# Filler matmuls on a zeroed operand through the tensor engine's start-up sequence

A Trainium2 kernel in raw Bass, reviewed for correctness before it was run.

## The reference

~~~python
import numpy as np
import jax
import jax.numpy as jnp
def _softmax(x, axis=-1):
    return jax.nn.softmax(x, axis=axis)
def _gelu(x):
    return jax.nn.gelu(x, approximate=True)
def _silu(x):
    return jax.nn.silu(x)
def _sigmoid(x):
    return jax.nn.sigmoid(x)
def _layernorm(x, axis=-1, eps=1e-05):
    m = jnp.mean(x, axis=axis, keepdims=True)
    v = jnp.var(x, axis=axis, keepdims=True)
    return (x - m) / jnp.sqrt(v + eps)
def _scatter_add(tgt, idx, src, axis=0):
    return tgt.at[idx].add(src)
def _segment_sum(src, seg, n):
    return jax.ops.segment_sum(src, seg, n)
kernel_name = 'mk_conv_seq_d2_conv_nhwc512_r4_353f43'
def setup_inputs(seed: int=0):
    np.random.seed(seed)
    _w = jnp.asarray
    def _rec_inputs():
        import jax
        import jax.numpy as jnp
        _gk = jax.random.key(seed)
        x = -0.0003929 + 0.9999 * jax.random.normal(jax.random.fold_in(_gk, 1), (8, 16, 16, 128), jnp.float32)
        return x
    x = _rec_inputs()
    def _L0_conv_setup():
        import jax, jax.numpy as jnp
        import numpy as np
        B, H, W, C = (8, 16, 16, 128)
        G = 32
        EPS = 1e-05
        def group_norm(x, scale, bias):
            b, h, w, c = x.shape
            xg = x.reshape(b, h, w, G, c // G)
            mean = jnp.mean(xg, axis=(1, 2, 4), keepdims=True)
            var = jnp.var(xg, axis=(1, 2, 4), keepdims=True)
            xg = (xg - mean) / jnp.sqrt(var + EPS)
            x = xg.reshape(b, h, w, c)
            return x * scale + bias
        def conv1x1(x, w, b):
            return jnp.einsum('bhwc,cd->bhwd', x, w) + b
        key = jax.random.key(seed)
        ks = jax.random.split(key, 10)
        init = lambda k, shape: jax.random.normal(k, shape, dtype=jnp.float32) * (1.0 / np.sqrt(C))
        return {'x': jax.random.normal(ks[0], (B, H, W, C), dtype=jnp.float32), 'gn_scale': jnp.ones((C,), dtype=jnp.float32), 'gn_bias': jnp.zeros((C,), dtype=jnp.float32), 'wq': init(ks[1], (C, C)), 'bq': jnp.zeros((C,), jnp.float32), 'wk': init(ks[2], (C, C)), 'bk': jnp.zeros((C,), jnp.float32), 'wv': init(ks[3], (C, C)), 'bv': jnp.zeros((C,), jnp.float32), 'wo': init(ks[4], (C, C)), 'bo': jnp.zeros((C,), jnp.float32)}
    _L0_conv_all = _L0_conv_setup()
    _L0_conv_in = {k: v for k, v in _L0_conv_all.items() if k in ('gn_scale', 'gn_bias', 'wq', 'bq', 'wk', 'bk', 'wv', 'bv', 'wo', 'bo')}
    del _L0_conv_all
    def _L1_conv_setup():
        import jax, jax.numpy as jnp
        import numpy as np
        N, H, W, C, HEADS = (8, 16, 16, 128, 8)
        HD = C // HEADS
        key = jax.random.key(seed)
        ks = jax.random.split(key, 5)
        x = jax.random.normal(ks[0], (N, H, W, C), dtype=jnp.float32)
        w_qkv = jax.random.normal(ks[1], (C, 3 * C), dtype=jnp.float32) / np.sqrt(C)
        b_qkv = jnp.zeros((3 * C,), dtype=jnp.float32)
        w_out = jax.random.normal(ks[2], (C, C), dtype=jnp.float32) / np.sqrt(C)
        b_out = jnp.zeros((C,), dtype=jnp.float32)
        gamma = jnp.ones((1, 1, 1, C), dtype=jnp.float32)
        beta = jnp.zeros((1, 1, 1, C), dtype=jnp.float32)
        return {'x': x, 'w_qkv': w_qkv, 'b_qkv': b_qkv, 'w_out': w_out, 'b_out': b_out, 'gamma': gamma, 'beta': beta}
    _L1_conv_all = _L1_conv_setup()
    _L1_conv_in = {k: v for k, v in _L1_conv_all.items() if k in ('w_qkv', 'b_qkv', 'w_out', 'b_out', 'gamma', 'beta')}
    del _L1_conv_all
    return {'x': x, 'L0_conv_gn_scale': _L0_conv_in['gn_scale'], 'L0_conv_gn_bias': _L0_conv_in['gn_bias'], 'L0_conv_wq': _L0_conv_in['wq'], 'L0_conv_bq': _L0_conv_in['bq'], 'L0_conv_wk': _L0_conv_in['wk'], 'L0_conv_bk': _L0_conv_in['bk'], 'L0_conv_wv': _L0_conv_in['wv'], 'L0_conv_bv': _L0_conv_in['bv'], 'L0_conv_wo': _L0_conv_in['wo'], 'L0_conv_bo': _L0_conv_in['bo'], 'L1_conv_w_qkv': _L1_conv_in['w_qkv'], 'L1_conv_b_qkv': _L1_conv_in['b_qkv'], 'L1_conv_w_out': _L1_conv_in['w_out'], 'L1_conv_b_out': _L1_conv_in['b_out'], 'L1_conv_gamma': _L1_conv_in['gamma'], 'L1_conv_beta': _L1_conv_in['beta']}
def reference(x, L0_conv_gn_scale, L0_conv_gn_bias, L0_conv_wq, L0_conv_bq, L0_conv_wk, L0_conv_bk, L0_conv_wv, L0_conv_bv, L0_conv_wo, L0_conv_bo, L1_conv_w_qkv, L1_conv_b_qkv, L1_conv_w_out, L1_conv_b_out, L1_conv_gamma, L1_conv_beta):
    import jax
    import jax.numpy as jnp
    def _L0_conv_ref(x, gn_scale, gn_bias, wq, bq, wk, bk, wv, bv, wo, bo):
        import jax, jax.numpy as jnp
        import numpy as np
        B, H, W, C = (8, 16, 16, 128)
        G = 32
        EPS = 1e-05
        def group_norm(x, scale, bias):
            b, h, w, c = x.shape
            xg = x.reshape(b, h, w, G, c // G)
            mean = jnp.mean(xg, axis=(1, 2, 4), keepdims=True)
            var = jnp.var(xg, axis=(1, 2, 4), keepdims=True)
            xg = (xg - mean) / jnp.sqrt(var + EPS)
            x = xg.reshape(b, h, w, c)
            return x * scale + bias
        def conv1x1(x, w, b):
            return jnp.einsum('bhwc,cd->bhwd', x, w) + b
        h = group_norm(x, gn_scale, gn_bias)
        q = conv1x1(h, wq, bq)
        k = conv1x1(h, wk, bk)
        v = conv1x1(h, wv, bv)
        b, hh, ww, c = h.shape
        n = hh * ww
        q = q.reshape(b, n, c)
        k = k.reshape(b, n, c)
        v = v.reshape(b, n, c)
        scores = jnp.einsum('bqc,bkc->bqk', q, k) * c ** (-0.5)
        attn = jax.nn.softmax(scores, axis=-1)
        out = jnp.einsum('bqk,bkc->bqc', attn, v).reshape(b, hh, ww, c)
        out = conv1x1(out, wo, bo)
        return out + x
    def _L1_conv_ref(x, w_qkv, b_qkv, w_out, b_out, gamma, beta):
        import jax, jax.numpy as jnp
        import numpy as np
        N, H, W, C, HEADS = (8, 16, 16, 128, 8)
        HD = C // HEADS
        n, h, w, c = x.shape
        heads, hd = (HEADS, c // HEADS)
        L = h * w
        identity = x
        qkv = jnp.einsum('nhwc,cd->nhwd', x, w_qkv) + b_qkv
        qkv = qkv.reshape(n, h, w, 3, heads, hd).transpose(3, 0, 4, 1, 2, 5)
        q, k, v = (qkv[0], qkv[1], qkv[2])
        q = q.reshape(n, heads, L, hd)
        k = k.reshape(n, heads, L, hd)
        v = v.reshape(n, heads, L, hd)
        q = jax.nn.softmax(q, axis=-1)
        k = jax.nn.softmax(k, axis=-2)
        context = jnp.einsum('nelk,neld->nekd', k, v)
        out = jnp.einsum('nekd,nelk->neld', context, q)
        out = out.reshape(n, heads, h, w, hd).transpose(0, 2, 3, 1, 4).reshape(n, h, w, c)
        out = jnp.einsum('nhwc,cd->nhwd', out, w_out) + b_out
        out = out * jax.nn.sigmoid(gamma) + beta
        return identity + out
    def _gn(v, G=32, eps=1e-05):
        B_, H_, W_, C_ = v.shape
        g = v.reshape(B_, H_, W_, G, C_ // G)
        m = jnp.mean(g, axis=(1, 2, 4), keepdims=True)
        s = jnp.var(g, axis=(1, 2, 4), keepdims=True)
        return ((g - m) / jnp.sqrt(s + eps)).reshape(v.shape)
    def _ln_c(v, eps=1e-06):
        m = jnp.mean(v, axis=-1, keepdims=True)
        s = jnp.var(v, axis=-1, keepdims=True)
        return (v - m) / jnp.sqrt(s + eps)
    def _ln_t(v, eps=1e-05):
        m = jnp.mean(v, axis=-1, keepdims=True)
        s = jnp.var(v, axis=-1, keepdims=True)
        return (v - m) / jnp.sqrt(s + eps)
    def _to_tokens(v):
        B_, H_, W_, C_ = v.shape
        return v.reshape(B_, H_ * W_, C_)
    def _from_tokens(t, like):
        return t.reshape(like.shape)
    x = _L0_conv_ref(x, L0_conv_gn_scale, L0_conv_gn_bias, L0_conv_wq, L0_conv_bq, L0_conv_wk, L0_conv_bk, L0_conv_wv, L0_conv_bv, L0_conv_wo, L0_conv_bo)
    x = _L1_conv_ref(x, L1_conv_w_qkv, L1_conv_b_qkv, L1_conv_w_out, L1_conv_b_out, L1_conv_gamma, L1_conv_beta)
    return x
_drawn_inputs = setup_inputs
def setup_inputs(seed=0):
    import zlib
    import numpy as np
    out = dict(_drawn_inputs(seed))
    spreads = {'L0_conv_gn_scale': (1.0, 0.2),
     'L0_conv_gn_bias': (0.0, 0.1),
     'L0_conv_bq': (0.0, 0.605),
     'L0_conv_bk': (0.0, 0.8),
     'L0_conv_bv': (0.0, 0.1),
     'L0_conv_bo': (0.0, 0.1),
     'L1_conv_b_qkv': (0.0, 0.1),
     'L1_conv_b_out': (0.0, 0.1),
     'L1_conv_gamma': (1.0, 0.6),
     'L1_conv_beta': (0.0, 0.1)}
    factors = {}
    for name, (base, spread) in spreads.items():
        noise = np.random.default_rng([zlib.crc32(name.encode()), seed]).standard_normal(out[name].shape)
        drawn = base * np.exp(spread * noise) if base else spread * noise
        out[name] = jnp.asarray(drawn.astype(out[name].dtype))
    for name, factor in factors.items():
        out[name] = (out[name] * factor).astype(out[name].dtype)
    return out
~~~

## The kernel before

This version passed the check below.

Parts that the change does not touch are left out, as marked.

~~~python
from contextlib import ExitStack
import concourse.bass as bass
from concourse import mybir
F32 = mybir.dt.float32
F32R = mybir.dt.float32r
ALU = mybir.AluOpType
ACT = mybir.ActivationFunctionType
AX_X = mybir.AxisListType.X
GROUPS = 32
HEADS = 8
EPS = 1e-05
def build(nc, x, gn_scale, gn_bias, wq, bq, wk, bk, wv, bv, wo, bo, w_qkv, b_qkv, w_out, b_out, gamma, beta, out):
    B, H, W, C = x.shape
    L = H * W
    P = 128
    J = L // P
    HD = C // HEADS
    GC = C // GROUPS
    SCALE = float(C) ** -0.5
    X_LOADS = [(0, 2), (2, 4), (4, 6), (6, 8)]
    STAT_SETS = [(0, 2), (2, 8)]
    assert C == P and J == 2 and B == 8
    x_d = x.rearrange("b h w c -> b (h w) c").rearrange("b (p j) c -> b p (j c)", j=J)
    y_d = out.rearrange("b h w c -> b (h w) c").rearrange("b (p j) c -> b p (j c)", j=J)
    with ExitStack() as ctx:
        def sb(name, shape, dt=F32):
            return ctx.enter_context(nc.sbuf_tensor(name, shape, dt))
        def ps(name, shape):
            return ctx.enter_context(nc.psum_tensor(name, shape, F32))
        def sem(name):
            return ctx.enter_context(nc.semaphore(name))
        ident = sb("ident", [P, P])
        group_neg = sb("group_neg", [P, P])
        head_mask = sb("head_mask", [P, P])
        wq_s, wk_s, wv_s, wo_s = (sb(n, [P, C]) for n in ("wq_s", "wk_s", "wv_s", "wo_s"))
        w1 = sb("w1", [P, 3, C])
        w1_hi = sb("w1_hi", [P, 3, C], F32R)
        w1_lo = sb("w1_lo", [P, 3, C], F32R)
        wout_s = sb("wout_s", [P, C])
        wout_sig = sb("wout_sig", [P, C])
        VECS = 11
        GNS, GNB, BQ, BV, BO, BQ1, BK1, BV1, BOUT, GAMMA, BETA = range(VECS)
        EARLY = BQ + 1
        vec_rows = sb("vec_rows", [VECS, C])
        turned = sb("turned", [P, 3 * C])
        wqT, wkT, wvT = (turned[:, n * C:(n + 1) * C] for n in range(3))
        vec = sb("vec", [P, VECS])
        ones = sb("ones", [P, P])
        bo_diag, bq1_diag, sig_diag, yb_diag = (sb(n, [P, C]) for n in ("bo_diag", "bq1_diag", "sig_diag", "yb_diag"))
        bq1_b = sb("bq1_b", [P, C])
        a_hi = sb("a_hi", [P, C], F32R)
        a_lo = sb("a_lo", [P, C], F32R)
        a_bias = sb("a_bias", [P, 1])
        wvo = sb("wvo", [P, C])
        bvb = sb("bvb", [P, C])
        bv1b = sb("bv1b", [P, C])
        val_bias = sb("val_bias", [P, C])
        y_bias = sb("y_bias", [P, C])
        sig_e, sig_d, sig, yb_t, yb_u = (sb(n, [P, 1]) for n in ("sig_e", "sig_d", "sig", "yb_t", "yb_u"))
        neg_half = sb("neg_half", [P, B])
        table_load = sb("table_load", [P, 1])
        def row(v, a=1):
            return v.rearrange("(a c) -> a c", a=a)
        LATE_VECTORS = [(BV, row(bv)), (BO, row(bo)), (BQ1, row(b_qkv, 3)), (BOUT, row(b_out)),
                        (GAMMA, gamma.rearrange("a b c d -> (a b c) d")), (BETA, beta.rearrange("a b c d -> (a b c) d"))]
        x_all = sb("x_all", [P, B, J * C])
        xT_all = sb("xT_all", [P, B, L])
        x1b_all = sb("x1b_all", [P, B, J * C])
        y_all = sb("y_all", [P, B, J * C])
        stats = sb("stats", [P, B, 6])
        mv = sb("mv", [P, B, 2])
        dev = sb("dev", [P, B])
        dev2 = sb("dev2", [P, B])
        var_t = sb("var_t", [P, B])
        var_g = sb("var_g", [P, B])
        rstd = sb("rstd", [P, B])
        gn_a = sb("gn_a", [P, B])
        neg_mean = sb("neg_mean", [P, B])
        gn_ba = sb("gn_ba", [P, B])
        gn_b = sb("gn_b", [P, B])
        hT = sb("hT", [P, L])
        hT_hi = sb("hT_hi", [P, L], F32R)
        hT_lo = sb("hT_lo", [P, L], F32R)
        uT_hi = sb("uT_hi", [P, L], F32R)
        uT_lo = sb("uT_lo", [P, L], F32R)
        vals = sb("vals", [P, J, C + 1])
        neg_smax = sb("neg_smax", [P, J])
        probs = sb("probs", [P, J, L])
        probsT = sb("probsT", [P, J, L])
        inv_sum = sb("inv_sum", [P, J])
        x1 = sb("x1", [P, J * C])
        x1T_hi = sb("x1T_hi", [P, L], F32R)
        x1T_lo = sb("x1T_lo", [P, L], F32R)
        neg_kmax = sb("neg_kmax", [P, 1])
        kT_exp = sb("kT_exp", [P, L])
        k_sum = sb("k_sum", [P, 1])
        k_inv = sb("k_inv", [P, 1])
        k_exp = sb("k_exp", [P, J * C])
        v1 = sb("v1", [P, J, C])
        q_b = sb("q_b", [P, J, C])
        q_max = sb("q_max", [P, J * HEADS])
        q_sh = sb("q_sh", [P, J * C])
        q_exp = sb("q_exp", [P, J * C])
        q_sum = sb("q_sum", [P, J * HEADS])
        q_inv = sb("q_inv", [P, J * HEADS])
        q_sm = sb("q_sm", [P, J * C])
        qT = sb("qT", [P, L])
        ctxT = sb("ctxT", [P, C])
        m_s = sb("m_s", [P, C])
        b_u = ps("b_u", [P, 512])
        b_val = ps("b_val", [P, 512])
        b_s = ps("b_s", [P, 512])
        b_att = ps("b_att", [P, 512])
        b_k = ps("b_k", [P, 512])
        b_qv = ps("b_qv", [P, 512])
        b_q = ps("b_q", [P, 512])
        b_y = ps("b_y", [P, 512])
        u_ps = b_u[:, 0:L]
        val_ps = b_val[:, 0:J * C].rearrange("p (j c) -> p j c", j=J)
        s_ps = b_s[:, :].rearrange("p (j l) -> p j l", j=J)
        att_ps = b_att[:, 0:J * (C + 1)].rearrange("p (j c) -> p j c", j=J)
        x1T_ps, kT_ps, k_ps = b_k[:, 0:L], b_k[:, L:2 * L], b_k[:, 0:L]
        qv_ps = b_qv[:, :].rearrange("p (j a c) -> p j a c", j=J, a=2)
        qT_ps = b_q[:, 0:L]
        ctx_ps, m_ps, y_ps = b_y[:, 0:C], b_y[:, C:2 * C], b_y[:, 2 * C:2 * C + J * C]
        XT_BANKS = [b_y, b_q, b_qv, b_k]
        xT_ps = [b[:, 0:L] for b in XT_BANKS]
        wT_ps, vecT_ps, a_ps, fold_ps, rows_ps = b_s, b_att, b_u, b_val, b_q
        val_bias_ps = b_att[:, C:2 * C]
        stat_ps = [b_val, b_y]
        x_in = [sem(f"x_in{n}") for n in range(len(X_LOADS))]
        qk_in, vo_in, w1_in, wout_in, vec_in, gn_in = (
            sem(n) for n in ("qk_in", "vo_in", "w1_in", "wout_in", "vec_in", "gn_in"))
        ones_ready = sem("ones_ready")
        zero_set, pool_set, ident_ready, group_ready, heads_ready, pow_ready = (
            sem(n) for n in ("zero_set", "pool_set", "ident_ready", "group_ready", "heads_ready", "pow_ready"))
        xT_done, stats_done, xT_copied = sem("xT_done"), sem("stats_done"), sem("xT_copied")
        wT_done, wT_copied, vecT_done, vec_ready = sem("wT_done"), sem("wT_copied"), sem("vecT_done"), sem("vec_ready")
        dve_own, pool_own = sem("dve_own"), sem("pool_own")
        stat_free, mean_copied, vecT_free, sig_ready = (
            sem(n) for n in ("stat_free", "mean_copied", "vecT_free", "sig_ready"))
        gnT_done, scales_ready, w1_hi_ready, val_bias_done, val_bias_ready = (
            sem(n) for n in ("gnT_done", "scales_ready", "w1_hi_ready", "val_bias_done", "val_bias_ready"))
        mv_ready, mean_done, dev_ready, var_done, var_ready = (
            sem(n) for n in ("mv_ready", "mean_done", "dev_ready", "var_done", "var_ready"))
        a_done, a_hi_ready, a_lo_ready, diag_ready, fold_done, fold_ready, w1_split = (
            sem(n) for n in ("a_done", "a_hi_ready", "a_lo_ready", "diag_ready", "fold_done", "fold_ready", "w1_split"))
        sig_exp, sig_diag_ready, sig_rows, wout_ready, y_rows_done, rows_ready = (
            sem(n) for n in ("sig_exp", "sig_diag_ready", "sig_rows", "wout_ready", "y_rows_done", "rows_ready"))
        h_ready, h_hi_ready, h_lo_ready = sem("h_ready"), sem("h_hi_ready"), sem("h_lo_ready")
        u_done, u_hi_ready, u_lo_ready = sem("u_done"), sem("u_hi_ready"), sem("u_lo_ready")
        val_done, val_ready = sem("val_done"), sem("val_ready")
        s_done, smax_ready, probs_ready = sem("s_done"), sem("smax_ready"), sem("probs_ready")
        pT_done, pT_ready, att_done = sem("pT_done"), sem("pT_ready"), sem("att_done")
        inv_ready, x1_ready, x1b_ready = sem("inv_ready"), sem("x1_ready"), sem("x1b_ready")
        x1T_done, x1T_hi_ready, x1T_lo_ready = sem("x1T_done"), sem("x1T_hi_ready"), sem("x1T_lo_ready")
        kT_done, kmax_ready, kexp_ready = sem("kT_done"), sem("kmax_ready"), sem("kexp_ready")
        kinv_ready, k_done, k_ready = sem("kinv_ready"), sem("k_done"), sem("k_ready")
        qv_done, v_ready, qb_ready, qmax_ready = sem("qv_done"), sem("v_ready"), sem("qb_ready"), sem("qmax_ready")
        qsh_ready, qexp_ready, qsum_ready, qinv_ready, q_ready = (
            sem(n) for n in ("qsh_ready", "qexp_ready", "qsum_ready", "qinv_ready", "q_ready"))
        qT_done, qT_ready, ctx_done, ctx_ready = sem("qT_done"), sem("qT_ready"), sem("ctx_done"), sem("ctx_ready")
        m_done, m_ready, y_done, y_ready = sem("m_done"), sem("m_ready"), sem("y_done"), sem("y_ready")
        stored = sem("stored")
        def active(b):
            return not isinstance(b, int) or 0 <= b < B
        def ready(eng, signal, b):
            eng.wait_ge(signal, b + 1)
        def freed(eng, signal, b):
            if not isinstance(b, int) or b > 0:
                eng.wait_ge(signal, b)
        def at(b, n):
            return isinstance(b, int) and b == n
        DEPTH = 4
        def pipeline(eng, step):
            for i in range(DEPTH + 1):
                step(i)
            with eng.Fori(DEPTH + 1, B) as i:
                step(i)
            for i in range(B, B + DEPTH):
                step(i)
        own_count = {}
        def own(eng, signal, ins):
            own_count[signal.name] = own_count.get(signal.name, 0) + 1
            ins.then_inc(signal, 1)
            eng.wait_ge(signal, own_count[signal.name])
        block = ctx.enter_context(nc.Block())
        @block.sync
        def _(sp):
            def load_x(n):
                a, b = X_LOADS[n]
                sp.dma_start(x_all[:, a:b, :], x_d[a:b].rearrange("b p f -> p b f")).then_inc(x_in[n], 16)
            def load_vec(r, v, signal):
                sp.dma_start(vec_rows[r:r + v.shape[0], :], v).then_inc(signal, 16)
            load_x(0)
            sp.dma_start(wq_s[:, :], wq).then_inc(qk_in, 16)
            sp.dma_start(wk_s[:, :], wk).then_inc(qk_in, 16)
            load_x(1)
            for r, v in ((GNS, gn_scale), (GNB, gn_bias), (BQ, bq)):
                load_vec(r, row(v), gn_in)
            load_x(2)
            sp.dma_start(wv_s[:, :], wv).then_inc(vo_in, 16)
            sp.dma_start(wo_s[:, :], wo).then_inc(vo_in, 16)
            for r, v in LATE_VECTORS:
                load_vec(r, v, vec_in)
            load_x(3)
            sp.dma_start(w1[:, :, :], w_qkv.rearrange("k (a c) -> k a c", a=3)).then_inc(w1_in, 16)
            sp.dma_start(wout_s[:, :], w_out).then_inc(wout_in, 16)
            with sp.Fori(0, B) as b:
                ready(sp, y_ready, b)
                sp.dma_start(y_d[b], y_all[:, b, :]).then_inc(stored, 16)
            sp.wait_ge(stored, 16 * B)
        @block.gpsimd
        def _(pool):
            pool.memset(ident[:, :], 0.0).then_inc(zero_set, 1)
            pool.wait_ge(zero_set, 1)
            pool.affine_select(out=ident[:, :], in_=ident[:, :], compare_op=ALU.not_equal, fill=1.0, base=0,
                               pattern=[[-1, P]], channel_multiplier=1).then_inc(ident_ready, 1)
            pool.memset(neg_half[:, :], -0.5)
            pool.memset(group_neg[:, :], -1.0 / GC)
            pool.memset(head_mask[:, :], 1.0).then_inc(pool_set, 1)
            n = 1
            for square, side, signal in ((group_neg, GC, group_ready), (head_mask, HD, heads_ready)):
                v = square[:, :].rearrange("p (g s) -> p g s", s=side)
                pool.wait_ge(pool_set, n)
                pool.affine_select(out=v, in_=v, compare_op=ALU.is_ge, fill=0.0, base=0,
                                   pattern=[[-side, C // side], [0, side]],
                                   channel_multiplier=1).then_inc(pool_set, 1)
                n += 1
                pool.wait_ge(pool_set, n)
                pool.affine_select(out=v, in_=v, compare_op=ALU.is_ge, fill=0.0, base=side - 1,
                                   pattern=[[side, C // side], [0, side]],
                                   channel_multiplier=-1).then_inc(signal, 1)
            pool.memset(vals[:, :, C:C + 1], 1.0)
            pool.memset(ones[:, :], 1.0).then_inc(ones_ready, 1)
            def inv_std(n):
                a, b = STAT_SETS[n]
                pool.wait_ge(var_ready, n + 1)
                pool.tensor_tensor(rstd[:, a:b], var_g[:, a:b], neg_half[:, a:b], ALU.pow).then_inc(pow_ready, 1)
            def set_deviations_1():
                a, b = STAT_SETS[1]
                pool.wait_ge(mean_copied, 1)
                pool.wait_ge(mv_ready, b)
# ... lines 244 to 402 left out
            def k_copy(b):
                if active(b):
                    ready(act, k_done, b)
                    freed(act, ctx_done, b)
                    act.activation(k_exp[:, :], k_ps, ACT.Copy).then_inc(k_ready, 1)
            def q_exp_n(b):
                if active(b):
                    ready(act, qsh_ready, b)
                    freed(act, q_ready, b)
                    act.activation(q_exp[:, :], q_sh[:, :], ACT.Exp).then_inc(qexp_ready, 1)
            def m_copy(b):
                if active(b):
                    ready(act, m_done, b)
                    ready(act, kinv_ready, b)
                    freed(act, y_done, b)
                    act.activation(m_s[:, :], m_ps, ACT.Copy, scale=k_inv[:, :]).then_inc(m_ready, 1)
            def qT_copy(b):
                if active(b):
                    ready(act, qT_done, b)
                    freed(act, y_done, b)
                    act.activation(qT[:, :], qT_ps, ACT.Copy).then_inc(qT_ready, 1)
            def step(i):
                h_high(i)
                if at(i, 0):
                    fold_copies()
                x1T_high(i - 2)
                s_exp(i - 1)
                if at(i - 1, 0):
                    var_copies()
                    w1_high()
                pT_copy(i - 1)
                k_exp_t(i - 2)
                m_copy(i - 3)
                u_high(i)
                if at(i, 0):
                    vec_copy()
                    xT_copies(5, B)
                    val_bias_copy()
                    stat_copies()
                if at(i, 1):
                    sigmoid_diagonals()
                qT_copy(i - 3)
                k_copy(i - 2)
                v_copy(i - 2)
                q_exp_n(i - 2)
            pipeline(act, step)
        @block.vector
        def _(dve):
            def channel_stats(b):
                dve.wait_ge(xT_done, b + 1)
                dve.bn_stats(stats[:, b, :], xT_ps[b % len(XT_BANKS)]).then_inc(stats_done, 1)
            def set_means(n):
                a, b = STAT_SETS[n]
                dve.wait_ge(stats_done, b)
                for k in range(a, b):
                    dve.bn_aggr(mv[:, k, :], stats[:, k, :]).then_inc(mv_ready, 1)
            def set_deviations(n):
                a, b = STAT_SETS[n]
                dve.wait_ge(mean_done, n + 1)
                own(dve, dve_own, dve.tensor_tensor(dev[:, a:b], mv[:, a:b, 0], stat_ps[n][:, a:b], ALU.add))
                own(dve, dve_own, dve.tensor_tensor(dev2[:, a:b], dev[:, a:b], dev[:, a:b], ALU.mult))
                dve.tensor_tensor(var_t[:, a:b], dev2[:, a:b], mv[:, a:b, 1], ALU.add).then_inc(dev_ready, 1)
            def set_variances(n):
                a, b = STAT_SETS[n]
                dve.wait_ge(var_done, n + 1)
                dve.tensor_scalar(var_g[:, a:b], stat_ps[n][:, B + a:B + b], -1.0, EPS,
                                  ALU.mult, ALU.add).then_inc(var_ready, 1)
                dve.tensor_copy(neg_mean[:, a:b], stat_ps[n][:, a:b]).then_inc(stat_free, 1)
            def set_scales(n):
                a, b = STAT_SETS[n]
                dve.wait_ge(pow_ready, n + 1)
                own(dve, dve_own, dve.tensor_scalar(gn_a[:, a:b], rstd[:, a:b], vec[:, GNS:GNS + 1], None, ALU.mult))
                own(dve, dve_own, dve.tensor_tensor(gn_ba[:, a:b], neg_mean[:, a:b], gn_a[:, a:b], ALU.mult))
                dve.tensor_scalar(gn_b[:, a:b], gn_ba[:, a:b], vec[:, GNB:GNB + 1], None,
                                  ALU.add).then_inc(scales_ready, 1)
            def more_stats(a, z):
                for b in range(a, z):
                    channel_stats(b)
            more_stats(0, 2)
            set_means(0)
            channel_stats(2)
            set_deviations(0)
            channel_stats(3)
            set_variances(0)
            dve.wait_ge(gnT_done, 1)
            dve.tensor_copy(vec[:, 0:EARLY], vecT_ps[:, 0:EARLY]).then_inc(vecT_free, 1)
            dve.wait_ge(a_hi_ready, 1)
            dve.scalar_tensor_tensor(out=a_lo[:, :], in0=a_ps[:, 0:C], scalar=SCALE, in1=a_hi[:, :].bitcast(F32),
                                     op0=ALU.mult, op1=ALU.subtract).then_inc(a_lo_ready, 1)
            channel_stats(4)
            dve.wait_ge(vecT_free, 1)
            set_scales(0)
            def h_norm(b):
                if active(b):
                    for n, (first, _) in enumerate(STAT_SETS):
                        if at(b, first):
                            dve.wait_ge(scales_ready, n + 1)
                    freed(dve, val_done, b)
                    freed(dve, h_lo_ready, b)
                    dve.tensor_scalar(hT[:, :], xT_all[:, b, :], gn_a[:, bass.ds(b, 1)], gn_b[:, bass.ds(b, 1)],
                                      ALU.mult, ALU.add).then_inc(h_ready, 1)
                    if at(b, 0):
                        dve.wait_ge(h_hi_ready, 1)
                        dve.wait_ge(h_ready, 1)
                        dve.tensor_tensor(hT_lo[:, :], hT[:, :], hT_hi[:, :].bitcast(F32),
                                          ALU.subtract).then_inc(h_lo_ready, 1)
            def u_low(b):
                if active(b):
                    ready(dve, u_hi_ready, b)
                    freed(dve, s_done, b)
                    dve.scalar_tensor_tensor(out=uT_lo[:, :], in0=u_ps, scalar=a_bias[:, :],
                                             in1=uT_hi[:, :].bitcast(F32), op0=ALU.add,
                                             op1=ALU.subtract).then_inc(u_lo_ready, 1)
            def val_copy(b):
                if active(b):
                    ready(dve, val_done, b)
                    freed(dve, att_done, b)
                    if at(b, 0):
                        dve.wait_ge(val_bias_ready, 1)
                    dve.tensor_tensor(vals[:, :, 0:C], val_ps, val_bias[:, :].unsqueeze(1).to_broadcast([P, J, C]),
                                      ALU.add).then_inc(val_ready, 1)
            def s_max(b):
                if active(b):
                    ready(dve, s_done, b)
                    freed(dve, probs_ready, b)
                    dve.tensor_reduce(neg_smax[:, :], s_ps, AX_X, ALU.max, negate=True).then_inc(smax_ready, 1)
            def x1_rows(b):
                if active(b):
                    ready(dve, att_done, b)
                    dve.reciprocal(inv_sum[:, :], att_ps[:, :, C]).then_inc(inv_ready, 1)
                    ready(dve, inv_ready, b)
                    freed(dve, x1T_done, b)
                    freed(dve, x1b_ready, b)
                    for j in range(J):
                        r = dve.scalar_tensor_tensor(out=x1[:, j * C:(j + 1) * C], in0=att_ps[:, j, 0:C],
                                                     scalar=inv_sum[:, j:j + 1],
                                                     in1=x_all[:, b, j * C:(j + 1) * C],
                                                     op0=ALU.mult, op1=ALU.add)
                    r.then_inc(x1_ready, 1)
            def x1T_low(b):
                if active(b):
                    ready(dve, x1T_hi_ready, b)
                    freed(dve, qv_done, b)
                    dve.tensor_tensor(x1T_lo[:, :], x1T_ps, x1T_hi[:, :].bitcast(F32),
                                      ALU.subtract).then_inc(x1T_lo_ready, 1)
            def k_max(b):
                if active(b):
                    ready(dve, kT_done, b)
                    freed(dve, kexp_ready, b)
                    dve.tensor_reduce(neg_kmax[:, :], kT_ps, AX_X, ALU.max, negate=True).then_inc(kmax_ready, 1)
            def k_recip(b):
                if active(b):
                    ready(dve, kexp_ready, b)
                    freed(dve, m_ready, b)
                    dve.reciprocal(k_inv[:, :], k_sum[:, :]).then_inc(kinv_ready, 1)
            def q_bias(b):
                if active(b):
# ... lines 560 to 576 left out
            def ctx_mask(b):
                if active(b):
                    ready(dve, ctx_done, b)
                    freed(dve, m_done, b)
                    if at(b, 0):
                        dve.wait_ge(heads_ready, 1)
                    dve.tensor_tensor(ctxT[:, :], ctx_ps, head_mask[:, :], ALU.mult).then_inc(ctx_ready, 1)
            def y_rows(b):
                if active(b):
                    ready(dve, y_done, b)
                    ready(dve, x1b_ready, b)
                    dve.tensor_tensor(y_all[:, b, :], y_ps, x1b_all[:, b, :], ALU.add).then_inc(y_ready, 1)
            def w1_low():
                dve.wait_ge(w1_in, 16)
                dve.wait_ge(w1_hi_ready, 1)
                dve.tensor_tensor(w1_lo[:, :, :], w1[:, :, :], w1_hi[:, :, :].bitcast(F32),
                                   ALU.subtract).then_inc(w1_split, 1)
            def set_sigmoid():
                dve.wait_ge(sig_exp, 1)
                own(dve, dve_own, dve.tensor_scalar(sig_d[:, :], sig_e[:, :], 1.0, None, ALU.add))
                own(dve, dve_own, dve.reciprocal(sig[:, :], sig_d[:, :]))
                own(dve, dve_own, dve.tensor_tensor(yb_t[:, :], vec[:, BOUT:BOUT + 1], sig[:, :], ALU.mult))
                dve.tensor_tensor(yb_u[:, :], yb_t[:, :], vec[:, BETA:BETA + 1], ALU.add).then_inc(sig_ready, 1)
            def set_wout():
                dve.wait_ge(wout_in, 16)
                dve.wait_ge(sig_rows, 1)
                dve.tensor_copy(bq1_b[:, :], rows_ps[:, C:2 * C])
                dve.tensor_tensor(wout_sig[:, :], wout_s[:, :], rows_ps[:, 0:C], ALU.mult).then_inc(wout_ready, 1)
            def set_y_bias():
                dve.wait_ge(y_rows_done, 1)
                dve.tensor_copy(y_bias[:, :], rows_ps[:, 2 * C:3 * C]).then_inc(rows_ready, 1)
            def step(i):
                s_max(i - 1)
                if at(i - 1, 1):
                    set_wout()
                y_rows(i - 4)
                x1T_low(i - 2)
                h_norm(i)
                q_sums(i - 3)
                ctx_mask(i - 3)
                k_max(i - 2)
                if at(i - 2, 0):
                    set_y_bias()
                val_copy(i - 1)
                if at(i - 1, 0):
                    set_sigmoid()
                    w1_low()
                q_bias(i - 2)
                q_maxima(i - 2)
                u_low(i)
                if at(i, 0):
                    more_stats(5, B)
                    set_means(1)
                k_recip(i - 2)
                x1_rows(i - 1)
            pipeline(dve, step)
        @block.tensor
        def _(pe):
            def x_transposes(b):
                for n, (a, z) in enumerate(X_LOADS):
                    if b == a:
                        pe.wait_ge(x_in[n], 16)
                if b >= len(XT_BANKS):
                    pe.wait_ge(xT_copied, b - len(XT_BANKS) + 1)
                for j in range(J):
                    t = pe.transpose(xT_ps[b % len(XT_BANKS)][:, j * P:(j + 1) * P], x_all[:, b, j * C:(j + 1) * C], ident[:, :])
                t.then_inc(xT_done, 1)
            def means(n):
                a, b = STAT_SETS[n]
                pe.wait_ge(mv_ready, b)
                if n:
                    pe.wait_ge(xT_copied, B)
                pe.matmul(stat_ps[n][:, a:b], group_neg[:, :], mv[:, a:b, 0], start=True, stop=True).then_inc(mean_done, 1)
            def variances(n):
                a, b = STAT_SETS[n]
                pe.wait_ge(dev_ready, n + 1)
                pe.matmul(stat_ps[n][:, B + a:B + b], group_neg[:, :], var_t[:, a:b],
                          start=True, stop=True).then_inc(var_done, 1)
            pe.wait_ge(ident_ready, 1)
            x_transposes(0)
            x_transposes(1)
            pe.wait_ge(qk_in, 32)
            pe.transpose(wT_ps[:, 0:C], wq_s[:, :], ident[:, :])
            pe.transpose(wT_ps[:, C:2 * C], wk_s[:, :], ident[:, :]).then_inc(wT_done, 1)
            x_transposes(2)
            pe.wait_ge(group_ready, 1)
            means(0)
            pe.wait_ge(wT_copied, 1)
            pe.matmul(a_ps[:, 0:C], wqT, wkT, start=True, stop=True).then_inc(a_done, 1)
            x_transposes(3)
            variances(0)
            pe.wait_ge(gn_in, 16 * EARLY)
            pe.transpose(vecT_ps[:, 0:EARLY], vec_rows[0:EARLY, :], ident[0:EARLY, 0:EARLY]).then_inc(gnT_done, 1)
            x_transposes(4)
            pe.wait_ge(vo_in, 32)
            pe.wait_ge(stat_free, 1)
            pe.transpose(wT_ps[:, 2 * C:3 * C], wv_s[:, :], ident[:, :]).then_inc(wT_done, 1)
            pe.wait_ge(vecT_free, 1)
            pe.matmul(fold_ps[:, 2 * C:2 * C + 1], wkT, vec[:, BQ:BQ + 1], start=True, stop=True)
            pe.wait_ge(wT_copied, 2)
            pe.matmul(fold_ps[:, 0:C], wvT, wo_s[:, :], start=True, stop=True).then_inc(fold_done, 1)
            def vec_transpose():
                pe.wait_ge(vec_in, 16 * len(LATE_VECTORS))
                pe.transpose(vecT_ps[:, 0:VECS], vec_rows[:, :], ident[0:VECS, 0:VECS]).then_inc(vecT_done, 1)
            def val_bias_rows():
                pe.wait_ge(diag_ready, 1)
                pe.wait_ge(ones_ready, 1)
                pe.matmul(val_bias_ps, bvb[:, :], wo_s[:, :], start=True, stop=False)
                pe.matmul(val_bias_ps, ones[:, :], bo_diag[:, :], start=False, stop=True).then_inc(val_bias_done, 1)
            def sigmoid_rows():
                pe.wait_ge(diag_ready, 2)
                pe.wait_ge(sig_diag_ready, 1)
                pe.matmul(rows_ps[:, 0:C], ones[:, :], sig_diag[:, :], start=True, stop=True)
                pe.matmul(rows_ps[:, C:2 * C], ones[:, :], bq1_diag[:, :], start=True, stop=True).then_inc(sig_rows, 1)
            def y_bias_rows():
                pe.wait_ge(wout_ready, 1)
                pe.matmul(rows_ps[:, 2 * C:3 * C], bv1b[:, :], wout_sig[:, :], start=True, stop=False)
                pe.matmul(rows_ps[:, 2 * C:3 * C], ones[:, :], yb_diag[:, :], start=False, stop=True).then_inc(y_rows_done, 1)
            def split_product(out_ps, w_hi, w_lo, m_hi, m_lo):
                pe.matmul(out_ps, w_hi, m_hi, start=True, stop=False)
                pe.matmul(out_ps, w_hi, m_lo, start=False, stop=False)
                return pe.matmul(out_ps, w_lo, m_hi, start=False, stop=True)
            def u_product(b):
                if active(b):
                    ready(pe, h_lo_ready, b)
                    ready(pe, h_hi_ready, b)
                    if at(b, 0):
                        pe.wait_ge(a_lo_ready, 1)
                    freed(pe, u_lo_ready, b)
                    split_product(u_ps, a_hi[:, :], a_lo[:, :], hT_hi[:, :], hT_lo[:, :]).then_inc(u_done, 1)
            def val_product(b):
                if active(b):
                    ready(pe, h_ready, b)
                    if at(b, 0):
                        pe.wait_ge(fold_ready, 2)
                    freed(pe, val_ready, b)
                    for j in range(J):
                        m = pe.matmul(val_ps[:, j, :], hT[:, j * P:(j + 1) * P], wvo[:, :], start=True, stop=True)
                    m.then_inc(val_done, 1)
            def s_product(b):
                if active(b):
                    ready(pe, u_lo_ready, b)
                    ready(pe, u_hi_ready, b)
                    freed(pe, pT_ready, b)
                    for j in range(J):
                        rows = slice(j * P, (j + 1) * P)
                        m = split_product(s_ps[:, j, :], uT_hi[:, rows], uT_lo[:, rows], hT_hi[:, :], hT_lo[:, :])
                    m.then_inc(s_done, 1)
            def p_transposes(b):
                if active(b):
                    ready(pe, probs_ready, b)
                    for k in range(J):
                        for j in range(J):
                            t = pe.transpose(s_ps[:, k, j * P:(j + 1) * P], probs[:, j, k * P:(k + 1) * P], ident[:, :])
                    t.then_inc(pT_done, 1)
            def att_product(b):
                if active(b):
                    ready(pe, pT_ready, b)
                    ready(pe, val_ready, b)
                    freed(pe, x1_ready, b)
                    for j in range(J):
                        for k in range(J):
                            m = pe.matmul(att_ps[:, j, :], probsT[:, k, j * P:(j + 1) * P], vals[:, k, :],
                                          start=(k == 0), stop=(k == J - 1))
                    m.then_inc(att_done, 1)
            def x1_transposes(b):
                if active(b):
                    ready(pe, x1_ready, b)
                    freed(pe, k_ready, b)
                    for j in range(J):
                        t = pe.transpose(x1T_ps[:, j * P:(j + 1) * P], x1[:, j * C:(j + 1) * C], ident[:, :])
                    t.then_inc(x1T_done, 1)
            def kT_product(b):
                if active(b):
                    ready(pe, x1T_lo_ready, b)
                    ready(pe, x1T_hi_ready, b)
                    if at(b, 0):
                        pe.wait_ge(w1_split, 1)
                    split_product(kT_ps, w1_hi[:, 1, :], w1_lo[:, 1, :], x1T_hi[:, :], x1T_lo[:, :]).then_inc(kT_done, 1)
            def qv_product(b):
# ... lines 757 to 781 left out
            def m_product(b):
                if active(b):
                    ready(pe, ctx_ready, b)
                    pe.matmul(m_ps, ctxT[:, :], wout_sig[:, :], start=True, stop=True).then_inc(m_done, 1)
            def q_transposes(b):
                if active(b):
# ... lines 788 to 794 left out
            def y_product(b):
                if active(b):
                    ready(pe, qT_ready, b)
                    ready(pe, m_ready, b)
                    for j in range(J):
                        m = pe.matmul(y_ps[:, j * C:(j + 1) * C], qT[:, j * P:(j + 1) * P], m_s[:, :],
                                      start=True, stop=True)
                    m.then_inc(y_done, 1)
            def step(i):
# ... lines 804 to 831 left out
_INS = ["x", "L0_conv_gn_scale", "L0_conv_gn_bias", "L0_conv_wq", "L0_conv_bq", "L0_conv_wk", "L0_conv_bk",
        "L0_conv_wv", "L0_conv_bv", "L0_conv_wo", "L0_conv_bo", "L1_conv_w_qkv", "L1_conv_b_qkv", "L1_conv_w_out",
        "L1_conv_b_out", "L1_conv_gamma", "L1_conv_beta"]
def kernel(**inputs):
# ... lines 836 to 840 left out
    for name in _INS:
        a = np.ascontiguousarray(inputs[name])
        arrays[f"in_{name}"] = a
        args.append(nc.dram_tensor(f"in_{name}", a.shape, mybir.dt.from_np(a.dtype), kind="ExternalInput").ap())
    y = nc.dram_tensor("out_y", inputs["x"].shape, F32, kind="ExternalOutput").ap()
# ... lines 846 to 849 left out
~~~

## The change

The tensor engine waits often during start-up, on loads, statistics and folds, so its clock can stay at or drop back to the slow rate before the pipelined loop begins. The change zeroes a small float32r tile `rest` once on the vector engine. It then issues short runs of throw-away matmuls on that tile at four points of the start-up sequence. Their products go to the upper half of `b_u`, columns that no other code uses, so the results of the kernel stay as they were.

~~~diff
--- before.py
+++ after.py
@@ -106,8 +106,9 @@
         q_sm = sb("q_sm", [P, J * C])
         qT = sb("qT", [P, L])
         ctxT = sb("ctxT", [P, C])
         m_s = sb("m_s", [P, C])
+        rest = sb("rest", [P, L], F32R)
         b_u = ps("b_u", [P, 512])
         b_val = ps("b_val", [P, 512])
         b_s = ps("b_s", [P, 512])
         b_att = ps("b_att", [P, 512])
@@ -161,8 +162,9 @@
             sem(n) for n in ("qsh_ready", "qexp_ready", "qsum_ready", "qinv_ready", "q_ready"))
         qT_done, qT_ready, ctx_done, ctx_ready = sem("qT_done"), sem("qT_ready"), sem("ctx_done"), sem("ctx_ready")
         m_done, m_ready, y_done, y_ready = sem("m_done"), sem("m_ready"), sem("y_done"), sem("y_ready")
         stored = sem("stored")
+        rest_set = sem("rest_set")
         def active(b):
             return not isinstance(b, int) or 0 <= b < B
         def ready(eng, signal, b):
             eng.wait_ge(signal, b + 1)
@@ -477,8 +479,9 @@
                                   ALU.add).then_inc(scales_ready, 1)
             def more_stats(a, z):
                 for b in range(a, z):
                     channel_stats(b)
+            dve.memset(rest[:, :].bitcast(F32), 0.0).then_inc(rest_set, 1)
             more_stats(0, 2)
             set_means(0)
             channel_stats(2)
             set_deviations(0)
@@ -651,20 +654,27 @@
                 a, b = STAT_SETS[n]
                 pe.wait_ge(dev_ready, n + 1)
                 pe.matmul(stat_ps[n][:, B + a:B + b], group_neg[:, :], var_t[:, a:b],
                           start=True, stop=True).then_inc(var_done, 1)
+            def turn_over(n):
+                for _ in range(n):
+                    pe.matmul(b_u[:, L:2 * L], rest[:, 0:P], rest[:, :], start=True, stop=True)
+            pe.wait_ge(rest_set, 1)
+            turn_over(11)
             pe.wait_ge(ident_ready, 1)
             x_transposes(0)
             x_transposes(1)
             pe.wait_ge(qk_in, 32)
             pe.transpose(wT_ps[:, 0:C], wq_s[:, :], ident[:, :])
             pe.transpose(wT_ps[:, C:2 * C], wk_s[:, :], ident[:, :]).then_inc(wT_done, 1)
             x_transposes(2)
+            turn_over(2)
             pe.wait_ge(group_ready, 1)
             means(0)
             pe.wait_ge(wT_copied, 1)
             pe.matmul(a_ps[:, 0:C], wqT, wkT, start=True, stop=True).then_inc(a_done, 1)
             x_transposes(3)
+            turn_over(2)
             variances(0)
             pe.wait_ge(gn_in, 16 * EARLY)
             pe.transpose(vecT_ps[:, 0:EARLY], vec_rows[0:EARLY, :], ident[0:EARLY, 0:EARLY]).then_inc(gnT_done, 1)
             x_transposes(4)
@@ -674,8 +684,9 @@
             pe.wait_ge(vecT_free, 1)
             pe.matmul(fold_ps[:, 2 * C:2 * C + 1], wkT, vec[:, BQ:BQ + 1], start=True, stop=True)
             pe.wait_ge(wT_copied, 2)
             pe.matmul(fold_ps[:, 0:C], wvT, wo_s[:, :], start=True, stop=True).then_inc(fold_done, 1)
+            turn_over(8)
             def vec_transpose():
                 pe.wait_ge(vec_in, 16 * len(LATE_VECTORS))
                 pe.transpose(vecT_ps[:, 0:VECS], vec_rows[:, :], ident[0:VECS, 0:VECS]).then_inc(vecT_done, 1)
             def val_bias_rows():
~~~

## The check

The check is the build for the chip, then a run in the instruction-level simulator with its race detector on. The run must end, and the outputs must be finite and agree with the reference within bounds. The ways it can end:

A. it passes
B. a data race: two accesses to the same memory (SBUF, PSUM or DRAM) that nothing orders, a PSUM bank conflict among them
C. a semaphore race: a wait that different increments can meet, or an increment or clear that is not ordered with a wait and can change what the wait sees
D. deadlock or hang: instructions wait on each other for ever, whether the build finds the cycle, the simulator stops, or the run times out
E. NaN or inf turns up in an output or on the way
F. wrong values: finite, but they differ from the reference by more than the check allows
G. a read of memory that was never written or still holds another tile's data, or an access out of bounds
H. the build refuses the kernel: no space, an operand or instruction that the hardware rules do not allow, or a check of the builder such as low-precision accumulation
I. the chip stops the program with an error

## The review, before the run

**PSUM bank `b_u` (highest risk).** `turn_over` writes `b_u[:, L:2 * L]`, which is columns 256 to 511. `a_ps` is the same bank: `wT_ps, vecT_ps, a_ps, fold_ps, rows_ps = b_s, b_att, b_u, b_val, b_q`. The columns are disjoint from `a_ps[:, 0:C]` and `u_ps`, so no byte is overwritten. Under "PSUM — Partial Sum Buffer" of the Trainium skill, however, a PE write collides with a ScalarE or VectorE access in the same bank and quadrant, even at other columns. Each call therefore has to be ordered against every reader of `a_ps`.

- `turn_over(11)` and the first `turn_over(2)` precede the matmul that signals `a_done`. Nothing has read `b_u` yet, so both are safe.
- The second `turn_over(2)` follows `a_done` and `x_transposes(3)`. After `a_done`, `a_hi` is made from `a_ps`; that code is omitted but is presumably on ScalarE. Between `a_done` and these writes PE waits on nothing: for b=3 there is no `x_in` wait (3 is not the start of a load) and no `xT_copied` wait (3 < 4). Nothing orders the `a_hi` read against two PE writes to the same bank.
- VectorE's `a_lo` read, `in0=a_ps[:, 0:C]`, sits behind `gnT_done`, which PE signals after the second `turn_over(2)`. That pair is ordered.
- `turn_over(8)` follows PE waits on `vecT_free` and `wT_copied` at 2. VectorE signals `vecT_free` before it waits on `a_hi_ready` and reads `a_ps` for `a_lo`. PE first waits on `a_lo_ready` in `u_product(0)`, after the eight writes. So `a_lo` is unordered with all eight.

In simulated time the fold matmul may hide the `a_lo` case. A detector that goes by semaphores still sees both pairs open. The rest of the visible kernel does not leave a PE write and a reader of one bank unordered. For example, `rows_ps[:, 2 * C:3 * C]` is written only after `wout_ready`.

**Written bits.** Each filler uses `start=True` and clears bits over the bank, but no accumulation group is open in `b_u`. The `a_ps` product is one matmul, and `u_product` comes after the last filler in PE order. Safe.

**`rest` in SBUF.** There is one writer, the memset with `.then_inc(rest_set, 1)`, and one reader behind `pe.wait_ge(rest_set, 1)`. All 128×256 elements are written, so nothing uninitialised is read. It costs 1 KiB per partition.

**Semaphores.** `rest_set` gets one increment and one wait of 1. The `own_count` values are unaffected because the memset does not use `own`. No other count changes.

**Deadlock.** The memset heads the VectorE queue and waits on nothing, and the fillers add no further wait. Safe.

**Shapes and numerics.** The stationary operand is [128,128], the moving operand [128,256], and the output is 256 fp32 columns within one bank. Zero times zero is finite, and columns 256 to 511 of `b_u` are never read. Outputs should be unchanged.

**Build.** The tile is F32R, but the memset writes it through `.bitcast(F32)`. The visible float32r tiles with a shown producer are written as F32R. A verifier that wants float32r operands produced as float32r could refuse this. Zero is exact in either format, but a check by dtype would not see that.

**PE rewriting its own output.** The fillers rewrite one region in program order on one engine, with no reader. The skill's PSUM page says PE's PSUM writes land in issue order. Safe.

The place that deserves least trust is the fillers issued after `a_done` into the bank that still holds `a_ps`: the second `turn_over(2)` against `a_hi`, and `turn_over(8)` against `a_lo`. Adding `pe.wait_ge(a_lo_ready, 1)` before `turn_over(8)` and moving the second `turn_over(2)` to a bank with no live reader would close both.

Chances: A 22%, B 56%, C 1%, D 1%, E 1%, F 1%, G 1%, H 16%, I 1%.

Forecast: B.

## The result

The version failed with a data race.

~~~text
PsumBankConflict: PSUM bank conflict (core 0): Activation READ(b_u) and the earlier PE WRITE(b_u) both use PSUM bank 0, partitions 0-31, and nothing orders them: the earlier instruction is PE instruction #27 and engine Activation is only synchronized with PE instructions through #23. Two engines may not access one 2048-byte PSUM bank within the same 32-partition quadrant at the same time, reads included and whether or not their bytes overlap (here partitions 0-127 on PE and 0-127 on Activation): the bank is one single-ported RAM per partition and the hardware does not arbitrate. On trn2 the NEFF runs to completion and NRT reports TRAINIUM_NC_ERROR_TYPE_PSUM_COLLISION (NRT_EXEC_COMPLETED_WITH_ERR, code 1004), a colliding read can return corrupted data and a colliding Activation or DVE write is mostly dropped; measured for every pairing of a PE write, an Activation read or write and a DVE read or write in one block, clean across quadrants and across banks. Order the two with a semaphore wait, or put them on different banks. (neuron-cc's scheduler fences such pairs, in a pass concourse does not run; Tile serializes the accesses to each PSUM bank.)
Prior Instruction I-906 :  PE Matmult out=[dt.float32@b_u_set+256:[[512, 128], [1, 256]]] in=[dt.float32r@rest_set:[[256, 128], [1, 256]], dt.float32r@rest_set:[[256, 128], [1, 128]]] start_tensor_calc=True stop_tensor_calc=True tile_size=(128, 128) tile_position=(0, 0) 
Current Instruction I-238 : ACT Activation wait:S[a_done]>=1 out=[dt.float32r@a_hi_set:[[128, 128], [1, 128]]] in=[dt.float32@b_u_set:[[512, 128], [1, 128]], 0, 0.08838834764831845, 0] func=ActivationFunctionType.Copy  update:S[a_hi_ready]++1
~~~

## The repair

A later version passed the same check. Against the failing version:

~~~diff
--- before.py
+++ after.py
@@ -651,19 +651,19 @@
                     pe.wait_ge(xT_copied, B)
                 pe.matmul(stat_ps[n][:, a:b], group_neg[:, :], mv[:, a:b, 0], start=True, stop=True).then_inc(mean_done, 1)
             def variances(n):
                 a, b = STAT_SETS[n]
                 pe.wait_ge(dev_ready, n + 1)
                 pe.matmul(stat_ps[n][:, B + a:B + b], group_neg[:, :], var_t[:, a:b],
                           start=True, stop=True).then_inc(var_done, 1)
             def turn_over(n):
                 for _ in range(n):
-                    pe.matmul(b_u[:, L:2 * L], rest[:, 0:P], rest[:, :], start=True, stop=True)
+                    pe.matmul(b_att[:, 0:L], rest[:, 0:P], rest[:, :], start=True, stop=True)
             pe.wait_ge(rest_set, 1)
             turn_over(11)
             pe.wait_ge(ident_ready, 1)
             x_transposes(0)
             x_transposes(1)
             pe.wait_ge(qk_in, 32)
             pe.transpose(wT_ps[:, 0:C], wq_s[:, :], ident[:, :])
             pe.transpose(wT_ps[:, C:2 * C], wk_s[:, :], ident[:, :]).then_inc(wT_done, 1)
             x_transposes(2)
~~~

## Why

**The fault.** The fillers write `b_u[:, L:2 * L]`, and `a_ps` is another name for the same PSUM bank, used here in columns 0 to 127: `wT_ps, vecT_ps, a_ps, fold_ps, rows_ps = b_s, b_att, b_u, b_val, b_q`. The columns are disjoint (256 to 511 against 0 to 127). The rule goes by bank and 32-partition quadrant, though, and both accesses cover partitions 0 to 127.

**Counting to the message.** Number PE's matmuls and transposes from 1, leaving waits out.

- `turn_over(11)` is #1 to #11.
- `x_transposes(0)` and `x_transposes(1)` are #12 to #15.
- The `wq_s` and `wk_s` transposes are #16 and #17.
- `x_transposes(2)` is #18 and #19.
- The first `turn_over(2)` is #20 and #21.
- `means(0)` is #22.
- The matmul into `a_ps[:, 0:C]`, which raises `a_done`, is #23.
- `x_transposes(3)` is #24 and #25.
- The second `turn_over(2)` is #26 and #27.

The tool says Activation is synchronised with PE "only" "through #23", and that the conflicting write is #27. The Activation instruction carries `wait:S[a_done]>=1`, so its knowledge of PE ends at #23. The conflicting write is the last filler of the second `turn_over(2)`.

**Order of events.** After #23 PE meets no wait before #27. In `x_transposes(3)`, 3 is not the start of any pair in `X_LOADS`, and 3 is below `len(XT_BANKS)`, which is 4. So PE runs straight on into `b_u`. Activation reads `a_ps` into `a_hi` as soon as it can after `a_done`. No semaphore goes from that read back to PE before the fillers.

**A second pair, not reported.** `turn_over(8)` follows `pe.wait_ge(vecT_free, 1)` and `pe.wait_ge(wT_copied, 2)`. VectorE raises `vecT_free` before its `a_lo` instruction, which also reads `a_ps`. PE's visible wait on `a_lo_ready` comes only in `u_product`, after the eight fillers. The code that raises `wT_copied` is left out, so this pair is open by the visible lines but not settled by a message.

**The repair.** One line changes: the filler's output becomes `b_att[:, 0:L]`. All 23 fillers leave `b_u`, so both pairs disappear.

The new bank is free at each call. In the visible code the first use of `b_att` is the `vecT_ps[:, 0:EARLY]` transpose that raises `gnT_done`. The first three calls, 11 + 2 + 2 fillers, come before it in PE order. VectorE then copies `vecT_ps` out and raises `vecT_free`, and PE waits on that before the `wkT` fold, hence before `turn_over(8)`. That wait was there already, and it now orders the eight fillers after the reader.

The fillers may overwrite the old transposed vectors, because those have been copied. Later products in `b_att` are written by PE after the last filler in program order. The repair is therefore a real cure in the visible code: a place in the start-up where each filler is already ordered against the bank's readers. It does not merely hide the pair from the detector.

**Unrelated.** The `rest` tile, its memset, `rest_set` and the filler counts are the same in both versions and play no part in the failure. The failing run also got past the build, and the repaired one passed with the same float32r operand. The memset through `.bitcast(F32)` is therefore accepted.

Whether the fillers gain any time is not shown.

## On a chip

Yes, if the two accesses overlap in time: "PSUM — Partial Sum Buffer" of the Trainium skill says that a matmul write and a ScalarE read in one bank and quadrant raise a collision error (status 1004) and that the reader mostly gets wrong data, here `a_hi`. Whether they would overlap in a given run on a chip is not shown.

## The review in hindsight

The review was right. The deciding step was to treat `b_u` as one bank shared with `a_ps` in spite of the disjoint columns. It then looked for a wait between `a_done` and the second `turn_over(2)`, and closed that search with numbers: "3 is not the start of a load" and "3 < 4". Its presumption that `a_hi` is made on ScalarE was confirmed by the message.

One weakness remains. "A detector that goes by semaphores still sees both pairs open" puts the `a_lo` pair on the same footing as the `a_hi` pair, though the code that raises `wT_copied` is left out and the run reports only `a_hi`. The 16% for a refused build, over the memset through `.bitcast(F32)`, was not borne out: the failing version reached the simulator, and the same operand is in the version that passed.

## What to carry to other kernels

When throw-away or warm-up matmuls are added, choose their output by bank and not by unused columns alone: list every alias of that bank, every engine that reads or writes it, and any live data or open accumulation group in it. At each call, find the semaphore by which PE knows that the last access by another engine has finished, or see that each such access waits on a signal that PE raises after the filler; a signal that PE itself raises does not hold PE back. Check also whether a wait already in the code covers one bank better than another, as `vecT_free` does here for `b_att`.
